# A change to a kernel

A Trainium2 kernel in Tile. Each change is traced through the code before it is run; then its result is given, and at the end why.

## The inputs

From the reference program:

~~~python
kernel_name = 'mk_conv_preact_d4_conv_nchw384_098fb3'
~~~

The reference program's inputs, by name, type and shape:

~~~text
x: float32 [8, 384, 32, 32]
L0_conv_in_proj_w: float32 [1536, 384]
L0_conv_conv_w: float32 [768, 3]
L0_conv_conv_b: float32 [768]
L0_conv_x_proj_w: float32 [56, 768]
L0_conv_dt_proj_w: float32 [768, 24]
L0_conv_dt_proj_b: float32 [768]
L0_conv_A_log: float32 [768, 16]
L0_conv_D: float32 [768]
L0_conv_out_proj_w: float32 [384, 768]
L1_conv_fft_filter: float32 [384, 8, 5]
L1_conv_w_in: float32 [384, 384]
L1_conv_w_dw: float32 [384, 1, 3, 3]
L1_conv_w_out: float32 [384, 192]
L2_conv_ln_w: float32 [384]
L2_conv_ln_b: float32 [384]
L2_conv_in_proj_w: float32 [1536, 384]
L2_conv_conv_w: float32 [768, 3]
L2_conv_conv_b: float32 [768]
L2_conv_x_proj_w: float32 [56, 768]
L2_conv_dt_proj_w: float32 [768, 24]
L2_conv_dt_proj_b: float32 [768]
L2_conv_A_log: float32 [768, 16]
L2_conv_D: float32 [768]
L2_conv_out_proj_w: float32 [384, 768]
L2_conv_mlp_w1: float32 [1536, 384]
L2_conv_mlp_b1: float32 [1536]
L2_conv_mlp_w2: float32 [384, 1536]
L2_conv_mlp_b2: float32 [384]
L3_conv_k: float32 [384, 1, 3, 3]
~~~

## The kernel

This version passes the check below.

~~~python
from collections import deque
from contextlib import ExitStack
import numpy as np
import concourse.bass as bass
import concourse.tile as tile
from concourse import mybir
from concourse._compat import with_exitstack
F32 = mybir.dt.float32
AF = mybir.ActivationFunctionType
ALU = mybir.AluOpType
PSUM = bass.MemoryType.PSUM
DRAM = bass.MemoryType.DRAM
P = 128
B, C, H, W = 8, 384, 32, 32
L = H * W
KC = C // P
DI = 2 * C
ND = DI // P
NS = 16
R = C // 16
DT0 = 2 * NS
RX = DT0 + 1 + R
T = 512
NCH = L // T
FF = 4 * C
NF = FF // P
Q96 = C // 4
PS = 8
GS = C // 32
GN_EPS = 1e-5
LN_EPS = 1e-5
E8 = 8
NSUB = 4
NQ = ND * NSUB
QUADS = [(k, s) for k in range(ND) for s in range(NSUB)]
NH = ND // 2
NEAR = [(k, m) for k in range(KC) for m in range(KC) if abs(k - m) <= 1]
AHEAD = 3
NDT = 7
NBANK = 3
SHARE = {"l0_": ((2, 2, 2, 2), (2, 2, 2, 2)), "l2_": ((2, 2, 2, 2), (2, 2, 2, 2))}
SET_EXP = "natural_log_exp_and_others"
def _flat(ap):
    return ap.rearrange("p a b -> p (a b)")
def _img(ap):
    return ap.rearrange("p (h w) -> p h w", w=W)
WAIT = "wait"
NEXT = "next"
EARLY = "early"
ROOM = {"l0_": (5.2, 3.0), "turn": (6.4, 3.0), "l2_": (6.4, 3.0)}
class Meter:
    def __init__(self, engine, work, key):
        self._engine, self._work, self._key = engine, work, key
    def __getattr__(self, name):
        call = getattr(self._engine, name)
        def counted(out_, *args, **kw):
            columns = 1
            for n in out_.shape[1:]:
                columns *= n
            self._work[self._key] += 0.1 + columns / 830
            return call(out_, *args, **kw)
        return counted
class Jobs:
    def __init__(self, work):
        self.work, self.jobs, self.needs = work, [], {}
        self.room = [0.0, 0.0]
    def add(self, kind, gen, first, last):
        self.jobs.append({"kind": kind, "gen": gen, "first": first, "last": last, "had": [], "got": None})
    def need(self, job):
        past, n = self.needs.get(job["kind"], ()), len(job["had"])
        return past[n] if n < len(past) else (1.0, 0.3)
    def piece(self, job):
        before = list(self.work)
        got = next(job["gen"], self)
        if got is WAIT:
            return False
        took = tuple(x - y for x, y in zip(self.work, before))
        job["had"].append(took)
        self.room = [x - y for x, y in zip(self.room, took)]
        job["got"] = got
        if got is self:
            self.needs[job["kind"]] = job["had"]
            self.jobs.remove(job)
        return True
    def in_order(self):
        return sorted(self.jobs, key=lambda job: job["last"])
    def begin(self, room):
        self.room = [max(min(x, y / 8), -y) + y for x, y in zip(self.room, room)]
        early = [job for job in self.in_order() if job["got"] is EARLY]
        for job in self.jobs:
            if job["got"] is NEXT:
                job["got"] = None
        if early:
            self.piece(early[0])
    def step(self, t, most=None):
        most = most and self.work[0] + most
        went = True
        while went and not (most and self.work[0] >= most):
            went = False
            for job in self.in_order():
                need = self.need(job)
                if job["got"] is None and job["first"] <= t and all(
                    y == 0 or x >= y - 0.1 for x, y in zip(self.room, need)
                ):
                    went = self.piece(job)
                    if went:
                        break
    def until(self, done):
        while not done():
            if not any(self.piece(job) for job in self.in_order()):
                raise RuntimeError("no job goes on")
@with_exitstack
def tile_conv_preact_d4(ctx: ExitStack, tc: tile.TileContext, a: dict, out: bass.AP):
    nc = tc.nc
    ctx.enter_context(tc.manual_schedule())
    const = ctx.enter_context(tc.tile_pool(name="const", bufs=1))
    dram = ctx.enter_context(tc.tile_pool(name="dram", bufs=1, space=DRAM))
    wk = ctx.enter_context(tc.tile_pool(name="wk", bufs=1))
    psg = ctx.enter_context(tc.tile_pool(name="psg", bufs=NBANK, space=PSUM))
    psa = ctx.enter_context(tc.tile_pool(name="psa", bufs=1, space=PSUM))
    psy = ctx.enter_context(tc.tile_pool(name="psy", bufs=1, space=PSUM))
    live = {"ps": 0, "dt": 0, "x": 0, "spm": False}
    work = [0.0, 0.0]
    jobs = Jobs(work)
    vector = Meter(nc.vector, work, 1)
    def mm(out_, lhsT, rhs, start=True, stop=True):
        columns = 1
        for n in rhs.shape[1:]:
            columns *= n
        work[0] += columns / 600
        nc.tensor.matmul(out_, lhsT, rhs, start=start, stop=stop)
    def ps_tile(name):
        while live["ps"] >= NBANK:
            yield WAIT
        live["ps"] += 1
        return psg.tile([P, 512], F32, tag="ps", name=name)
    def ps_done():
        live["ps"] -= 1
    def pipe(units, deep=2):
        flying = []
        units = deque(units)
        while units or flying:
            went = bool(flying)
            for f in list(flying):
                if f["stages"]:
                    f["stages"].popleft()(f["ps"])
                settle(f)
                if not f["stages"]:
                    flying.remove(f)
            if units and live["ps"] < NBANK and len(flying) < deep:
                went = True
                name, stages = units.popleft()
                live["ps"] += 1
                ps = psg.tile([P, 512], F32, tag="ps", name=name)
                stages[0](ps)
                f = {"stages": deque(stages[1:]), "ps": ps, "bank": True}
                settle(f)
                if f["stages"]:
                    flying.append(f)
            if units or flying:
                yield None if went else WAIT
    def settle(f):
        if f["bank"] and (not f["stages"] or f["stages"][0] is None):
            f["bank"] = False
            ps_done()
            if f["stages"]:
                f["stages"].popleft()
    def both(*stages):
        def run(ps):
            for stage in stages:
                stage(ps)
        return run
    act_set = {"now": None}
    def act(out_, in_, func, **kw):
        if func in (AF.Exp, AF.Ln):
            if act_set["now"] != "exp":
                nc.scalar.preload_act_table_set(SET_EXP)
                act_set["now"] = "exp"
        elif func not in (AF.Identity, AF.Copy, AF.Square, AF.Abs):
            act_set["now"] = func
        nc.scalar.activation(out_, in_, func, **kw)
    def exp_again():
        nc.scalar.preload_act_table_set(SET_EXP)
        act_set["now"] = "exp"
    def rsqrt(out_, in_, eps):
        act(out_, in_, AF.Ln, bias=eps)
        act(out_, out_, AF.Exp, scale=-0.5)
    gmat = const.tile([P, len(NEAR), P], F32, name="gmat")
    nc.sync.dma_start(gmat, a["c_group"].rearrange("q p c -> p q c"))
    sely = const.tile([P, NSUB, 32], F32, name="sely")
    nc.sync.dma_start(sely, a["c_sely"])
    selr = const.tile([P, NSUB, P], F32, name="selr")
    nc.sync.dma_start(selr, a["c_selr"])
    one_row = const.tile([RX, 1], F32, name="one_row")
    nc.sync.dma_start(one_row, a["c_one"])
    eps_gn = const.tile([P, 1], F32, name="eps_gn")
    nc.vector.memset(eps_gn, GN_EPS)
    eps_ln = const.tile([P, 1], F32, name="eps_ln")
    nc.vector.memset(eps_ln, LN_EPS)
    eye = const.tile([P, P], F32, name="eye")
    nc.sync.dma_start(eye, a["c_eye"])
    carry = const.tile([P, 4 * NQ], F32, name="carry")
    vec2 = const.tile([P, 48], F32, name="vec2")
    nc.sync.dma_start(vec2, a["l23_vec"])
    ln_w, ln_b, b1, b2 = (
        vec2[:, 0:3], vec2[:, 3:6], vec2[:, 6 : 6 + NF], vec2[:, 18:21],
    )
    dw3 = vec2[:, 21:48].rearrange("p (k t) -> p k t", t=9)
    ln_mean = const.tile([P, P], F32, name="ln_mean")
    nc.vector.memset(ln_mean, 1.0 / C)
    dAs = [psa.tile([P, T], F32, name=f"dA{j}") for j in range(4)]
    x_mid = dram.tile([B, C, L], F32, name="x_mid")
    def group_stats(block, all_read=lambda: None, between=None):
        st = wk.tile([P, KC, 2, 6], F32, tag="st", name="st", bufs=2)
        mv = wk.tile([P, KC, 2], F32, tag="mv", name="mv", bufs=2)
        for h in range(2):
            for k in range(KC):
                v, then = block(h, k)
                vector.bn_stats(st[:, k, h, :], v)
                then()
                if h == 1 and k == KC - 1:
                    all_read()
                yield between
        for k in range(KC):
            vector.bn_aggr(mv[:, k, :], _flat(st[:, k]))
        yield NEXT
        def group_mean(v):
            ps = yield from ps_tile("ps_gn")
            for m in range(KC):
                ks = [k for k, m_ in NEAR if m_ == m]
                for k in ks:
                    mm(
                        ps[:, m : m + 1],
                        gmat[:, NEAR.index((k, m)), :],
                        v[:, k, :],
                        start=k == ks[0],
                        stop=k == ks[-1],
                    )
            return ps[:, 0:KC].unsqueeze(2)
        ps = yield from group_mean(mv[:, :, 0:1])
        nmean = wk.tile([P, KC, 1], F32, tag="gnm", name="gnm", bufs=2)
        act(nmean, ps, AF.Copy, scale=-1.0)
        ps_done()
        dv = wk.tile([P, KC, 1], F32, tag="gdv", name="gdv", bufs=2)
        nc.gpsimd.tensor_add(dv, mv[:, :, 0:1], nmean)
        nc.gpsimd.tensor_mul(dv, dv, dv)
        nc.gpsimd.tensor_add(dv, dv, mv[:, :, 1:2])
        yield NEXT
        ps = yield from group_mean(dv)
        rstd = wk.tile([P, KC, 1], F32, tag="grstd", name="grstd", bufs=3)
        rsqrt(rstd, ps, eps_gn)
        ps_done()
        nbias = wk.tile([P, KC, 1], F32, tag="gnb", name="gnb", bufs=3)
        nc.gpsimd.tensor_mul(nbias, nmean, rstd)
        yield NEXT
        return rstd, nbias
    def group_norm(dst, src, k, stats):
        rstd, nbias = stats
        act(dst, src, AF.Identity, scale=rstd[:, k, :], bias=nbias[:, k, :])
    def load_rows(tile_, src, k=KC):
        nc.sync.dma_start(tile_, src.rearrange("(k p) l -> p k l", k=k))
    def load_mamba(pre):
        w = {}
        w["vec"] = wk.tile([P, ND, 4], F32, tag="w_vec", name="w_vec", bufs=2)
        nc.sync.dma_start(w["vec"], a[pre + "vec"])
        w["A"] = wk.tile([P, 4 * NQ], F32, tag="w_A", name="w_A", bufs=2)
        nc.sync.dma_start(w["A"], a[pre + "A"])
        w["in"] = wk.tile([P, KC, 2 * DI], F32, tag="w_in", name="w_in")
        for k in range(KC):
            nc.sync.dma_start(w["in"][:, k, :], a[pre + "in_proj"][k * P : (k + 1) * P, :])
        w["x"] = wk.tile([P, ND, RX], F32, tag="w_x", name="w_x")
        load_rows(w["x"], a[pre + "x_proj"], ND)
        w["dt"] = wk.tile([RX, DI], F32, tag="w_dt", name="w_dt")
        nc.sync.dma_start(w["dt"][DT0:RX, :], a[pre + "dt_proj"])
        nc.sync.dma_start(w["dt"][0:DT0, 0 : 2 * P], a["c_selbc"])
        act(w["A"], w["A"], AF.Exp)
        vector.tensor_scalar_mul(w["A"], w["A"], -1.0)
        return w
    def load_diagonal(w, pre):
        w["D"] = wk.tile([P, ND, P], F32, tag="w_D", name="w_D")
        nc.sync.dma_start(w["D"], a[pre + "D"].rearrange("d p q -> p d q"))
    def load_out(w, pre):
        w["out"] = wk.tile([P, ND, C], F32, tag="w_out", name="w_out")
        load_rows(w["out"], a[pre + "out_proj"], ND)
    def depthwise(pool, rows, todo):
        taps = [(n, t) for n in range(len(todo)) for t in range(9)]
        def diagonal(q):
            if q < len(taps):
                n, t = taps[q]
                d = pool.tile([P, rows], F32, tag="diag", name="diag", bufs=4)
                act(d[:rows], eye[:rows, :rows], AF.Copy, scale=todo[n][0][:, t : t + 1])
                return d[:rows]
        ready = deque(diagonal(q) for q in range(3))
        yield NEXT
        for q, (n, t) in enumerate(taps):
            if t == 0:
                ps = yield from ps_tile("ps_dw")
            _, window, take = todo[n]
            ready.append(diagonal(q + 3))
            mm(
                _img(ps[:rows]), ready.popleft(), window(t // 3, t % 3), start=t == 0,
                stop=t == 8,
            )
            if t == 8:
                take(ps[:rows])
                ps_done()
            if t % 3 == 2:
                yield
    def load_half(s):
        x = wk.tile([P, KC, T], F32, tag="xf", name="xf")
        load_rows(x, s["src"][s["b"], :, s["c"] * T : (s["c"] + 1) * T])
        return x
    def measure(s):
        blocks = [(h, k) for h in range(2) for k in range(KC)]
        loaded = {}
        def load(q):
            if q < len(blocks):
                h, k = blocks[q]
                x = loaded[h, k] = wk.tile([P, T], F32, tag="spm", name="xk", bufs=2)
                nc.sync.dma_start(
                    x, s["src"][s["b"], k * P : (k + 1) * P, h * T : (h + 1) * T]
                )
        live["spm"] = True
        load(0)
        load(1)
        yield NEXT
        def block(h, k):
            return loaded.pop((h, k)), lambda: load(blocks.index((h, k)) + 2)
        def all_read():
            live["spm"] = False
        s["stats"] = yield from group_stats(block, all_read, NEXT)
    def project(s, d, at):
        def run(ps):
            for k in range(KC):
                mm(
                    ps,
                    s["w"]["in"][:, k, at + d * P : at + (d + 1) * P],
                    s["xn"][:, k, :],
                    start=k == 0,
                    stop=k == KC - 1,
                )
        return run
    def gates(s, h):
        while "normed" not in s or (
            h == 0 and s["n"] > 0 and "half" not in chunks[s["n"] - 1]
        ):
            yield WAIT
        z = s["z", h] = wk.tile([P, NH, T], F32, tag="z", name="z", bufs=2)
        def evict(d):
            return lambda ps: act(z[:, d, :], ps, AF.Copy)
        yield from pipe(
            ("ps_z", [both(project(s, h * NH + d, DI), evict(d))]) for d in range(NH)
        )
        yield EARLY
        act(_flat(z), _flat(z), AF.Silu)
        exp_again()
        s["gates", h] = True
        yield
    def layer_norm(xn):
        ps = yield from ps_tile("ps_ln")
        for k in range(KC):
            mm(ps, ln_mean, xn[:, k, :], start=k == 0, stop=k == KC - 1)
        for k in range(KC):
            vector.tensor_sub(xn[:, k, :], xn[:, k, :], ps)
        ps_done()
        yield NEXT
        while live["spm"]:
            yield WAIT
        ps = yield from ps_tile("ps_lv")
        for k in range(KC):
            sq = wk.tile([P, T], F32, tag="spm", name="sq", bufs=2)
            act(sq, xn[:, k, :], AF.Square)
            mm(ps, ln_mean, sq, start=k == 0, stop=k == KC - 1)
        rsqrt(ps, ps, eps_ln)
        yield
        for k in range(KC):
            vector.scalar_tensor_tensor(
                xn[:, k, :], xn[:, k, :], ln_w[:, k : k + 1], ps, ALU.mult, ALU.mult
            )
        ps_done()
        yield NEXT
        for k in range(KC):
            act(xn[:, k, :], xn[:, k, :], AF.Identity, bias=ln_b[:, k : k + 1])
        yield NEXT
    def front(s):
        c, n = s["c"], s["n"]
        while n > 0 and ("gates", 1) not in chunks[n - 1]:
            yield WAIT
        xn = s["xn"] = load_half(s)
        if n % (B * NCH) == 0:
            layer_w[s["pre"]] = load_mamba(s["pre"])
        w = s["w"] = layer_w[s["pre"]]
        vec = w["vec"]
        yield NEXT
        for k in range(KC):
            group_norm(xn[:, k, :], xn[:, k, :], k, chunks[n - c]["stats"])
        yield NEXT
        if s["pre"] == "l2_":
            yield from layer_norm(xn)
        s["normed"] = True
        while n > 1 and "free" not in chunks[n - 2]:
            yield WAIT
        uh = s["u"] = [wk.tile([P, NH, T], F32, tag="u", name="u", bufs=4) for _ in range(2)]
        u = [uh[d // NH][:, d % NH, :] for d in range(ND)]
        if c < NCH - 1:
            s["xt"] = wk.tile([P, ND, 2], F32, tag="xt", name="xt")
        def tap(d):
            def run(ps):
                act(u[d], ps, AF.Identity, scale=vec[:, d, 2:3], bias=vec[:, d, 3:4])
                if c < NCH - 1:
                    act(s["xt"][:, d, :], ps[:, T - 2 : T], AF.Copy)
            return run
        def taps(d):
            def run(ps):
                for j in (1, 2):
                    vector.scalar_tensor_tensor(
                        u[d][:, j:T], ps[:, 0 : T - j], vec[:, d, 2 - j : 3 - j],
                        u[d][:, j:T], ALU.mult, ALU.add,
                    )
            return run
        yield from pipe(
            ("ps_in", [both(project(s, d, 0), tap(d), taps(d))]) for d in range(ND)
        )
        if c > 0:
            prev = chunks[n - 1]["xt"]
            hal = wk.tile([P, ND, 3], F32, tag="hal", name="hal")
            nc.gpsimd.tensor_mul(
                hal[:, :, 0:2], prev, vec[:, :, 0:1].to_broadcast([P, ND, 2])
            )
            nc.gpsimd.tensor_mul(hal[:, :, 2:3], prev[:, :, 1:2], vec[:, :, 1:2])
            nc.gpsimd.tensor_add(hal[:, :, 0:1], hal[:, :, 0:1], hal[:, :, 2:3])
            for h in range(2):
                nc.gpsimd.tensor_add(
                    uh[h][:, :, 0:2], uh[h][:, :, 0:2], hal[:, h * NH : (h + 1) * NH, 0:2]
                )
        yield EARLY
        for h in range(2):
            act(_flat(uh[h]), _flat(uh[h]), AF.Silu)
        exp_again()
        yield NEXT
        ps = yield from ps_tile("ps_x")
        for d in range(ND):
            mm(ps[:RX, :], w["x"][:, d, :], u[d], start=d == 0, stop=d == ND - 1)
        dbc = wk.tile([RX, T], F32, tag="dbc", name="dbc")
        act(dbc, ps[:RX, :], AF.Identity, bias=one_row)
        ps_done()
        yield NEXT
        bc = s["bc"] = wk.tile([P, 2, T], F32, tag="bc", name="bc", bufs=2)
        s["dt"], s["dud"] = {}, {}
        def spread(j):
            return both(
                lambda ps: mm(ps, w["dt"][0:DT0, j * P : (j + 1) * P], dbc[0:DT0, :]),
                lambda ps: act(bc[:, j, :], ps, AF.Copy),
            )
        def step_dt(d):
            got = {}
            def log(ps):
                mm(ps, w["dt"][DT0:RX, d * P : (d + 1) * P], dbc[DT0:RX, :])
                v = got["m"] = wk.tile([P, T], F32, tag="spm", name="spm", bufs=2)
                act(v, ps, AF.Abs)
                act(v, v, AF.Exp, scale=-1.0)
                act(v, v, AF.Ln, bias=1.0)
            def plus(ps):
                v = s["dt"][d] = wk.tile([P, T], F32, tag="dt", name="dt", bufs=NDT)
                vector.scalar_tensor_tensor(v, ps, 0.0, got["m"], ALU.max, ALU.add)
            def times_u(ps):
                v = got["du"] = wk.tile([P, T], F32, tag="du", name="du", bufs=2)
                nc.gpsimd.tensor_mul(v, s["dt"][d], u[d])
            def spill(ps):
                to = s["dud"][d] = dram.tile(
                    [NSUB * E8, 4, T], F32, tag="dud", name="dud", bufs=2 * ND
                )
                for j in range(4):
                    nc.sync.dma_start(to[:, j, :], got["du"][32 * j : 32 * (j + 1), :])
            return [both(log, plus), None, both(times_u, spill)]
        yield from pipe([("ps_bc", [spread(j)]) for j in range(2)])
        yield
        flying = []
        for d in range(ND):
            while live["dt"] >= NDT or live["spm"]:
                yield WAIT
            live["dt"] += 1
            flying.append(pipe([("ps_dt", step_dt(d))]))
            flying = [f for f in flying if next(f, f) is not f]
            yield NEXT
        while flying:
            flying = [f for f in flying if next(f, f) is not f]
            yield NEXT
    def begin(s, i):
        k, sub = QUADS[i]
        t = s["g", i] = wk.tile([P, 4, T], F32, tag="g", name="g", bufs=AHEAD + 1)
        nc.sync.dma_start(
            _flat(t),
            s["dud"][k][E8 * sub : E8 * (sub + 1)].rearrange("e j t -> e (j t)")
            .unsqueeze(0).to_broadcast([NS, E8, 4 * T]),
        )
    def times(s, i):
        for j in (0, 2):
            g = s["g", i][:, j : j + 2, :]
            nc.gpsimd.tensor_mul(
                g, g, s["bc"][:, 0, :].unsqueeze(1).to_broadcast([P, 2, T])
            )
    def decay(s, i):
        k, sub = QUADS[i]
        for j in range(4):
            rows = slice(32 * j, 32 * (j + 1))
            mm(dAs[j], selr[rows, sub, :], s["dt"][k][rows, :])
        if sub == NSUB - 1:
            live["dt"] -= 1
        for j in range(4):
            act(dAs[j], dAs[j], AF.Exp, scale=s["w"]["A"][:, 4 * i + j : 4 * i + j + 1])
    def scan(s, i):
        g = s["g", i]
        own = SHARE[s["pre"]][s["c"]][i % NSUB]
        for j in range(4):
            q = 4 * i + j
            nc.vector.tensor_tensor_scan(
                dAs[j] if j < own else g[:, j, :],
                dAs[j],
                g[:, j, :],
                0.0 if s["c"] == 0 else carry[:, q : q + 1],
                ALU.mult,
                ALU.add,
            )
            if j < own:
                if s["c"] < NCH - 1:
                    nc.vector.tensor_copy(carry[:, q : q + 1], dAs[j][:, T - 1 : T])
                nc.vector.tensor_mul(g[:, j, :], dAs[j], s["bc"][:, 1, :])
        if s["c"] < NCH - 1:
            nc.vector.tensor_copy(
                carry[:, 4 * i + own : 4 * i + 4].unsqueeze(2), g[:, own:4, T - 1 : T]
            )
        g = g[:, own:4, :]
        nc.gpsimd.tensor_mul(
            g, g, s["bc"][:, 1, :].unsqueeze(1).to_broadcast([P, 4 - own, T])
        )
    def gather(s, i):
        k, sub = QUADS[i]
        if sub == 0:
            s["y", k] = psy.tile([P, T], F32, tag="y", name="y")
        y = s["y", k]
        g = s.pop(("g", i))
        for j in range(4):
            mm(y[32 * j : 32 * (j + 1), :], sely[:, sub, :], g[:, j, :], sub == 0, False)
        if sub == NSUB - 1:
            u = s["u"][k // NH][:, k % NH, :]
            mm(y, s["w"]["D"][:, k, :], u, start=False)
            nc.vector.tensor_mul(u, y, s["z", k // NH][:, k % NH, :])
            if k == NH - 1:
                s["half"] = True
    def out_proj(s):
        while live["x"] == 3 or s["n"] > 0 and "ended" not in chunks[s["n"] - 1]:
            yield WAIT
        live["x"] += 1
        x = s["x"] = wk.tile([P, KC, T], F32, tag="x", name="x", bufs=3)
        load_rows(x, s["src"][s["b"], :, s["c"] * T : (s["c"] + 1) * T])
        last = s["pre"] == "l2_"
        if last:
            while "done" not in chunks[B * NCH - 1]:
                yield WAIT
            if p2 is None:
                open_p2()
            s["weights"] = weights()
            s["t"] = [p2.tile([P, T], F32, tag="t", name="t", bufs=3) for _ in range(KC)]
        def part(m, h):
            def run(ps):
                for d in range(h * NH, (h + 1) * NH):
                    mm(
                        ps, s["w"]["out"][:, d, m * P : (m + 1) * P],
                        s["u"][h][:, d % NH, :], start=d == 0, stop=d == ND - 1,
                    )
            return run
        def stages(m):
            if last:
                return [part(m, 0), both(part(m, 1), lambda ps: act(s["t"][m], ps, AF.Copy))]
            return [
                part(m, 0),
                both(part(m, 1), lambda ps: vector.tensor_add(x[:, m, :], ps, x[:, m, :])),
            ]
        yield from pipe(("ps_out", stages(m)) for m in range(KC))
        s["free"] = True
    def finish(s):
        yield from out_proj(s)
        t = NQ * s["n"]
        if s["n"] == B * NCH - 1:
            load_out(layer_w["l2_"], "l2_")
        if s["pre"] == "l2_":
            yield from mlp(s)
        s["ended"] = True
        if s["pre"] == "l2_":
            if s["c"] == NCH - 1:
                jobs.add("layer3", layer3(s), 0, t + 3 * NQ - 1)
        elif s["c"] == NCH - 1:
            until = 2 * NQ + 3 if s["n"] == B * NCH - 1 else 3 * NQ - 2
            jobs.add("layer1", layer1(s), 0, t + until)
    p2 = None
    ph = ExitStack()
    p1 = ph.enter_context(tc.tile_pool(name="p1", bufs=1))
    w1in = p1.tile([P, KC, C], F32, name="w1in")
    w1out = p1.tile([Q96, 2, C], F32, name="w1out")
    w1dw = p1.tile([Q96, 4, 9], F32, name="w1dw")
    dft = p1.tile([P, P], F32, name="dft")
    idft = p1.tile([P, P], F32, name="idft")
    gain = p1.tile([P, C], F32, name="gain")
    tp = p1.tile([Q96, 4, H + 2, W + 2], F32, name="tp")
    def load_layer1():
        load_rows(w1in, a["l1_w_in"])
        load_rows(w1out, a["l1_w_out"], 2)
        load_rows(w1dw, a["l1_w_dw"], 4)
        nc.sync.dma_start(dft, a["c_dft"])
        nc.sync.dma_start(idft, a["c_idft"])
        filt = p1.tile([40, C], F32, tag="tpix", name="filt", bufs=2)
        spread = p1.tile([40, P], F32, tag="tpix", name="spread", bufs=2)
        nc.sync.dma_start(filt, a["l1_filter"])
        nc.sync.dma_start(spread, a["c_spread"])
        yield
        ps = yield from ps_tile("ps_gain")
        mm(ps[:, :C], spread, filt)
        yield
        vector.tensor_copy(gain, ps[:, :C])
        ps_done()
        nc.gpsimd.memset(tp.rearrange("p k h w -> p (k h w)"), 0.0)
        yield
    def patch_pair(xl, hb, pp):
        got = {}
        def pixels(ps):
            for k in range(KC):
                mm(ps[:, :C], xl[:, k, pp, :], w1in[:, k, :], start=k == 0, stop=k == KC - 1)
            got["t"] = p1.tile([P, C], F32, tag="tpix", name="tpix", bufs=2)
            act(got["t"], ps[:, :C], AF.Copy)
        def frequencies(ps):
            mm(ps[:, :C], dft, got["t"])
        def filtered(ps):
            vector.tensor_mul(got["t"], ps[:, :C], gain)
        def back(ps):
            for j in range(4):
                mm(
                    ps[:Q96, j * P : (j + 1) * P], got["t"][:, j * Q96 : (j + 1) * Q96], idft
                )
            for j in range(4):
                act(
                    tp[:, j, 1 + PS * hb : 1 + PS * (hb + 1),
                       1 + 2 * PS * pp : 1 + 2 * PS * (pp + 1)],
                    ps[:Q96, j * P : (j + 1) * P].rearrange("p (h w) -> p h w", w=2 * PS),
                    AF.Copy,
                )
        return pixels, both(frequencies, filtered), back
    def layer1(s):
        b = s["b"]
        x = [chunks[s["n"] - 1]["x"], s["x"]]
        gn = yield from group_stats(lambda h, k: (x[h][:, k, :], lambda: None))
        for hb in range(H // PS):
            xl = p1.tile([P, KC, 2, P], F32, tag="xl", name="xl")
            for k in range(KC):
                group_norm(
                    xl[:, k].rearrange("p g (h w) -> p h g w", w=2 * PS),
                    x[hb // 2][:, k, hb % 2 * 256 : (hb % 2 + 1) * 256].rearrange(
                        "p (h g w) -> p h g w", g=2, w=2 * PS
                    ),
                    k,
                    gn,
                )
            yield NEXT
            for stages in zip(*(patch_pair(xl, hb, pp) for pp in range(2))):
                yield from pipe(("ps_t", [stage]) for stage in stages)
                yield NEXT
        for hf in range(2):
            gate = p1.tile([Q96, 2, 512], F32, tag="acc", name="gate")
            def some(j):
                def window(dy, dx):
                    return tp[:, j, 16 * hf + dy : 16 * hf + dy + 16, dx : dx + W]
                def take(ps):
                    if j < 2:
                        act(gate[:, j, :], ps, AF.Copy)
                    else:
                        vector.tensor_mul(gate[:, j - 2, :], ps, gate[:, j - 2, :])
                return w1dw[:, j, :], window, take
            yield from depthwise(p1, Q96, [some(j) for j in range(2)])
            yield EARLY
            act(_flat(gate), _flat(gate), AF.Gelu)
            exp_again()
            yield from depthwise(p1, Q96, [some(j) for j in range(2, 4)])
            yield NEXT
            def outward(m):
                def run(ps):
                    for j in range(2):
                        mm(
                            ps, w1out[:, j, m * P : (m + 1) * P], gate[:, j, :],
                            start=j == 0, stop=j == 1,
                        )
                xc = x[hf][:, m, :]
                return [both(run, lambda ps: vector.tensor_add(xc, ps, xc))]
            yield from pipe(("ps_o1", outward(m)) for m in range(KC))
            yield
            rows = slice(hf * 512, (hf + 1) * 512)
            nc.sync.dma_start(x_mid[b, :, rows].rearrange("(k p) l -> p k l", p=P), x[hf])
        live["x"] -= NCH
        s["done"] = True
    TH = T // 2
    NFH = NF // 2
    xp = None
    def open_p2():
        nonlocal p2, xp
        ph.close()
        p2 = ph.enter_context(tc.tile_pool(name="p2", bufs=1))
        xp = p2.tile([P, H + 2, W + 2], F32, name="xp")
        nc.gpsimd.memset(_flat(xp), 0.0)
    def weights():
        parts = [a["l2_mlp_w1"][f : f + 2].rearrange("f p k q -> p f k q") for f in range(0, NF, 2)]
        parts += [
            a["l2_mlp_w2"][m][:, g * NFH : (g + 1) * NFH, :]
            for m in range(KC)
            for g in range(2)
        ]
        parts = deque(parts + parts)
        loaded = deque()
        def more():
            if parts:
                w = p2.tile([P, NFH, P], F32, tag="mw", name="mw", bufs=4)
                part = parts.popleft()
                to = w if len(part.shape) == 3 else w.rearrange("p (f k) q -> p f k q", f=2)
                nc.sync.dma_start(to, part)
                loaded.append(w)
        for _ in range(4):
            more()
        return loaded, more
    def mlp(s):
        x = s["x"]
        loaded, more = s["weights"]
        first = True
        def take():
            nonlocal first
            if not first:
                more()
            first = False
            return loaded.popleft()
        for half in range(2):
            cols = slice(half * TH, (half + 1) * TH)
            h1 = p2.tile([P, NF, TH], F32, tag="h1", name="h1")
            def up(f):
                def run(q):
                    def run_q(ps):
                        if q == 0:
                            now[0] = take()
                        cols_q = slice(q * TH, (q + 1) * TH)
                        for k in range(KC):
                            mm(
                                ps[:, cols_q], now[0][:, q * KC + k, :],
                                s["t"][k][:, cols], start=k == 0, stop=k == KC - 1,
                            )
                        act(
                            h1[:, f + q, :], ps[:, cols_q], AF.Identity,
                            bias=b1[:, f + q : f + q + 1],
                        )
                    return run_q
                now = [None]
                return [run(0), run(1)]
            yield from pipe([("ps_up", up(f)) for f in range(0, NF, 2)], deep=1)
            yield EARLY
            for q in range(2):
                part = _flat(h1[:, q * NFH : (q + 1) * NFH, :])
                act(part, part, AF.Gelu)
            exp_again()
            yield NEXT
            def down(m):
                def sum_up(g, third):
                    def run(ps):
                        if third == 0:
                            now[0] = take()
                        for f in range(third * KC, (third + 1) * KC):
                            mm(
                                ps[:, :TH], now[0][:, f, :], h1[:, g * NFH + f, :],
                                start=g == 0 and f == 0, stop=g == 1 and f == NFH - 1,
                            )
                    return run
                now = [None]
                def add(ps):
                    xc = x[:, m, cols]
                    vector.scalar_tensor_tensor(
                        xc, ps[:, :TH], b2[:, m : m + 1], xc, ALU.add, ALU.add
                    )
                return [sum_up(0, 0), sum_up(0, 1), sum_up(1, 0), both(sum_up(1, 1), add)]
            yield from pipe([("ps_dn", down(m)) for m in range(KC)], deep=1)
    def layer3(s):
        b = s["b"]
        x = [chunks[s["n"] - 1]["x"], s["x"]]
        gn = yield from group_stats(lambda h, k: (x[h][:, k, :], lambda: None))
        for k in range(KC):
            for h in range(2):
                group_norm(
                    xp[:, 1 + 16 * h : 17 + 16 * h, 1 : W + 1], _img(x[h][:, k, :]), k, gn
                )
            for hf in range(2):
                rows = slice(hf * 512, (hf + 1) * 512)
                def window(dy, dx):
                    return xp[:, 16 * hf + dy : 16 * hf + dy + 16, dx : dx + W]
                def take(ps):
                    acc = p2.tile([P, T], F32, tag="acc", name="acc")
                    vector.tensor_add(acc, ps, x[hf][:, k, :])
                    nc.sync.dma_start(out[b, k * P : (k + 1) * P, rows], acc)
                yield from depthwise(p2, P, [(dw3[:, k, :], window, take)])
        live["x"] -= NCH
    layer_w = {}
    chunks = [
        {"pre": pre, "src": src, "b": b, "c": c, "n": (q * B + b) * NCH + c}
        for q, (pre, src) in enumerate((("l0_", a["x"]), ("l2_", x_mid)))
        for b in range(B)
        for c in range(NCH)
    ]
    steps = [(s, i) for s in chunks for i in range(NQ)]
    total = len(steps)
    jobs.add("measure", measure(chunks[0]), 0, 0)
    jobs.add("front0", front(chunks[0]), 0, 0)
    jobs.add("gates", gates(chunks[0], 0), 0, 1)
    jobs.add("load", load_layer1(), 0, 2)
    jobs.until(lambda: ("gates", 0) in chunks[0])
    load_diagonal(layer_w["l0_"], "l0_")
    jobs.until(lambda: not jobs.jobs)
    load_out(layer_w["l0_"], "l0_")
    for t in range(AHEAD):
        begin(*steps[t])
    times(*steps[0])
    decay(*steps[0])
    for t in range(total):
        s, i = steps[t]
        n = s["n"]
        later = chunks[n + 1] if n + 1 < len(chunks) else None
        if i == 0:
            jobs.add("gates", gates(s, 1), t + 1, t + 8)
            if s["c"] == 0 and n + NCH < len(chunks):
                jobs.add("measure", measure(chunks[n + NCH]), t, t + NQ + 4)
            if later:
                jobs.add("front%d" % (later["pre"] == "l2_"), front(later), t + 3, t + 14)
                jobs.add("gates", gates(later, 0), t + 13, t + NQ + 2)
        if i == 3 and n == B * NCH:
            load_diagonal(s["w"], s["pre"])
        if i % (NH * NSUB) == NSUB:
            jobs.until(lambda: ("gates", i // (NH * NSUB)) in s)
        if t + 1 < total:
            times(*steps[t + 1])
        scan(s, i)
        jobs.begin(ROOM["turn" if n == B * NCH else s["pre"]])
        jobs.step(t, 2.0)
        if t > 0:
            p, q = steps[t - 1]
            gather(p, q)
            if q == NQ - 1:
                end = 10 if p["pre"] == "l0_" else 23 if p["c"] == 0 else 16
                jobs.add("end%d" % (p["pre"] == "l2_"), finish(p), t + 1, t + end)
        if t + AHEAD < total:
            p, q = steps[t + AHEAD]
            jobs.until(lambda: p.get("dud", {}).get(QUADS[q][0]))
            begin(p, q)
        jobs.step(t)
        if t + 1 < total:
            decay(*steps[t + 1])
    gather(*steps[-1])
    jobs.add("end1", finish(steps[-1][0]), 0, total)
    jobs.until(lambda: not jobs.jobs)
    ph.close()
def _constants():
    ch = np.arange(C) // GS
    group = (ch[:, None] == ch[None, :]) / GS
    y, x = np.meshgrid(np.arange(PS), np.arange(PS), indexing="ij")
    rows, spread = [], []
    for l in range(PS // 2 + 1):
        for k in range(PS):
            phase = 2 * np.pi * (k * y + l * x) / PS
            own = l in (0, PS // 2)
            if own and k in (0, PS // 2):
                basis = [np.cos(phase) / PS]
            elif own and k > PS // 2:
                continue
            else:
                basis = [np.sqrt(2) * f(phase) / PS for f in (np.cos, np.sin)]
            e = np.zeros((PS, PS // 2 + 1))
            e[k, l] += 0.5 if own else 1.0
            e[-k % PS if own else k, l] += 0.5 if own else 0.0
            for v in basis:
                rows.append(v)
                spread.append(e.reshape(-1))
    basis = np.stack(rows)
    both = np.zeros((2, PS * PS, PS, 2, PS))
    for i in range(2):
        both[i, :, :, i, :] = basis
    both = both.reshape(P, P)
    spread = np.concatenate([np.stack(spread)] * 2)
    selbc = np.zeros((DT0, 2, NS, E8))
    sely = np.zeros((NS, E8, NSUB, 32))
    selr = np.zeros((4, NSUB, E8, NSUB, NS, E8))
    for n in range(NS):
        for j in range(2):
            selbc[j * NS + n, j, n, :] = 1.0
        for e in range(E8):
            for s in range(NSUB):
                sely[n, e, s, E8 * s + e] = 1.0
                selr[:, s, e, s, n, e] = 1.0
    one = np.zeros((RX, 1))
    one[DT0] = 1.0
    f = np.float32
    return {
        "c_group": np.stack(
            [group[k * P : (k + 1) * P, m * P : (m + 1) * P] for k, m in NEAR]
        ).astype(f),
        "c_dft": np.ascontiguousarray(both.T).astype(f),
        "c_idft": both.astype(f),
        "c_spread": np.ascontiguousarray(spread.T).astype(f),
        "c_selbc": selbc.reshape(DT0, 2 * P).astype(f),
        "c_sely": sely.reshape(P, NSUB, 32).astype(f),
        "c_selr": selr.reshape(P, NSUB, P).astype(f),
        "c_one": one.astype(f),
        "c_eye": np.eye(P, dtype=f),
    }
def _blocks(v, p=P):
    v = v.reshape(-1, p, v.shape[1] if v.ndim > 1 else 1)
    return np.ascontiguousarray(v.transpose(1, 0, 2))
def kernel(**inputs):
    import concourse.bacc as bacc
    from concourse.bass_utils import run_bass_kernel_spmd
    g = {k: np.asarray(v) for k, v in inputs.items()}
    def t(v):
        return np.ascontiguousarray(v.T)
    arrays = {"x": np.ascontiguousarray(g["x"].reshape(B, C, L))}
    for n, pre in (("l0_", "L0_conv_"), ("l2_", "L2_conv_")):
        for m in ("in_proj", "out_proj"):
            arrays[n + m] = t(g[f"{pre}{m}_w"])
        xw = g[f"{pre}x_proj_w"]
        arrays[n + "x_proj"] = t(np.concatenate([xw[R:], np.zeros((1, DI), xw.dtype), xw[:R]]))
        arrays[n + "dt_proj"] = np.concatenate(
            [g[f"{pre}dt_proj_b"].reshape(1, DI), t(g[f"{pre}dt_proj_w"])]
        )
        arrays[n + "vec"] = np.concatenate(
            [_blocks(g[pre + m]) for m in ("conv_w", "conv_b")], axis=2
        )
        arrays[n + "D"] = np.stack([np.diag(v) for v in g[pre + "D"].reshape(ND, P)])
        arrays[n + "A"] = np.ascontiguousarray(
            g[pre + "A_log"].reshape(ND, 4, NSUB, E8, NS).transpose(4, 3, 0, 2, 1)
        ).reshape(P, 4 * NQ)
    arrays["l1_w_in"] = t(g["L1_conv_w_in"])
    arrays["l1_w_out"] = t(g["L1_conv_w_out"])
    arrays["l1_w_dw"] = np.ascontiguousarray(g["L1_conv_w_dw"].reshape(C, 9))
    arrays["l1_filter"] = t(g["L1_conv_fft_filter"].reshape(C, 40))
    arrays["l2_mlp_w1"] = np.ascontiguousarray(
        g["L2_conv_mlp_w1"].reshape(NF, P, KC, P).transpose(0, 3, 2, 1)
    )
    arrays["l2_mlp_w2"] = np.ascontiguousarray(
        g["L2_conv_mlp_w2"].reshape(KC, P, NF, P).transpose(0, 3, 2, 1)
    )
    arrays["l23_vec"] = np.concatenate(
        [
            _blocks(v).reshape(P, -1)
            for v in (
                g["L2_conv_ln_w"],
                g["L2_conv_ln_b"],
                g["L2_conv_mlp_b1"],
                g["L2_conv_mlp_b2"],
                g["L3_conv_k"].reshape(C, 9),
            )
        ],
        axis=1,
    )
    arrays.update(_constants())
    nc = bacc.Bacc("TRN2", target_bir_lowering=False, num_devices=1)
    aps = {
        k: nc.dram_tensor(f"in_{k}", v.shape, mybir.dt.from_np(v.dtype), kind="ExternalInput").ap()
        for k, v in arrays.items()
    }
    out = nc.dram_tensor("out_0", (B, C, L), F32, kind="ExternalOutput").ap()
    with tile.TileContext(nc) as tc:
        tile_conv_preact_d4(tc, aps, out)
    r = run_bass_kernel_spmd(nc, [{f"in_{k}": v for k, v in arrays.items()}], core_ids=[0])
    return r.results[0]["out_0"].reshape(B, C, H, W)
~~~

## The check

Each version is built for the chip and then run in the instruction-level simulator with its race detector on. The run must end, and the outputs must be finite and agree with the reference within bounds. A version can fail by a data race, a semaphore race, a deadlock, NaN or inf, wrong values, a read of memory that it has not written, or a refusal by the build. The simulator fills memory that was never written with NaN and refuses most reads of bytes that still belong to an earlier tile. Tile gives a tile its slot at its first write; tiles of one tag take their slots in the order in which the code first writes them, while other ready work may be reordered; a deadlock over slots is found when the kernel is built. The race detector takes semaphore waits and drains, with what follows from them, as order. Queue order serves between TensorE's matmuls and transposes, except in the row-tile case below; on another engine it does not order a compute instruction's write after an earlier compute instruction's read, whatever the distance. It also counts as data races, when nothing orders them, two engines on one PSUM bank and 32-partition quadrant, reads included; two matmuls from different row tiles of one tiling mode into one bank and quadrant; and two Pool instructions in which different Q7 cores both read or both write the same 16 partitions, the cores being counted from each operand's start partition. A wait on an engine's compute instruction covers its earlier compute instructions. Most reads of SBUF or PSUM bytes last written under another tensor's name are refused, padding included.

## Change 1, to the kernel above

~~~diff
--- before.py
+++ after.py
@@ -60,10 +60,13 @@
             self._work[self._key] += 0.1 + columns / 830
             return call(out_, *args, **kw)
         return counted
+WORK={}
+FORCED={}
+CUR=[-1]
 class Jobs:
     def __init__(self, work):
         self.work, self.jobs, self.needs = work, [], {}
-        self.room = [0.0, 0.0]
+        self.room = [0.0, 0.0]; self.cur=0
     def add(self, kind, gen, first, last):
         self.jobs.append({"kind": kind, "gen": gen, "first": first, "last": last, "had": [], "got": None})
     def need(self, job):
@@ -72,6 +75,7 @@
     def piece(self, job):
         before = list(self.work)
         got = next(job["gen"], self)
+        if 192<=self.cur<240 and got is not WAIT: print("J", self.cur//24, self.cur%24, job["kind"], job["last"]-self.cur, 'DONE' if got is self else got, [round(x-y,1) for x,y in zip(self.work,before)], [round(x,1) for x in self.room])
         if got is WAIT:
             return False
         took = tuple(x - y for x, y in zip(self.work, before))
@@ -105,9 +109,11 @@
                     went = self.piece(job)
                     if went:
                         break
-    def until(self, done):
+    def until(self, done, kind=None):
         while not done():
-            if not any(self.piece(job) for job in self.in_order()):
+            FORCED.setdefault(CUR[0],[]).append(kind)
+            late = [job for job in self.in_order() if job["kind"] == kind]
+            if not any(self.piece(job) for job in late + self.in_order()):
                 raise RuntimeError("no job goes on")
 @with_exitstack
 def tile_conv_preact_d4(ctx: ExitStack, tc: tile.TileContext, a: dict, out: bass.AP):
@@ -119,7 +125,7 @@
     psg = ctx.enter_context(tc.tile_pool(name="psg", bufs=NBANK, space=PSUM))
     psa = ctx.enter_context(tc.tile_pool(name="psa", bufs=1, space=PSUM))
     psy = ctx.enter_context(tc.tile_pool(name="psy", bufs=1, space=PSUM))
-    live = {"ps": 0, "dt": 0, "x": 0, "spm": False}
+    live = {"ps": 0, "dt": 0, "x": 0, "spm": 0}
     work = [0.0, 0.0]
     jobs = Jobs(work)
     vector = Meter(nc.vector, work, 1)
@@ -320,14 +326,16 @@
                 nc.sync.dma_start(
                     x, s["src"][s["b"], k * P : (k + 1) * P, h * T : (h + 1) * T]
                 )
-        live["spm"] = True
+        while live["spm"]:
+            yield WAIT
+        live["spm"] = 2
         load(0)
         load(1)
         yield NEXT
         def block(h, k):
             return loaded.pop((h, k)), lambda: load(blocks.index((h, k)) + 2)
         def all_read():
-            live["spm"] = False
+            live["spm"] = 0
         s["stats"] = yield from group_stats(block, all_read, NEXT)
     def project(s, d, at):
         def run(ps):
@@ -384,7 +392,7 @@
         yield NEXT
     def front(s):
         c, n = s["c"], s["n"]
-        while n > 0 and ("gates", 1) not in chunks[n - 1]:
+        while n > 0 and ("gates", 1) not in chunks[n - 1] or "stats" not in chunks[n - c]:
             yield WAIT
         xn = s["xn"] = load_half(s)
         if n % (B * NCH) == 0:
@@ -579,8 +587,8 @@
             ]
         yield from pipe(("ps_out", stages(m)) for m in range(KC))
         s["free"] = True
+        jobs.add("end%d" % last, finish(s), 0, NQ * (s["n"] + 1) + 18)
     def finish(s):
-        yield from out_proj(s)
         t = NQ * s["n"]
         if s["n"] == B * NCH - 1:
             load_out(layer_w["l2_"], "l2_")
@@ -589,10 +597,9 @@
         s["ended"] = True
         if s["pre"] == "l2_":
             if s["c"] == NCH - 1:
-                jobs.add("layer3", layer3(s), 0, t + 3 * NQ - 1)
+                jobs.add("layer3", layer3(s), 0, t + 2 * NQ + 14)
         elif s["c"] == NCH - 1:
-            until = 2 * NQ + 3 if s["n"] == B * NCH - 1 else 3 * NQ - 2
-            jobs.add("layer1", layer1(s), 0, t + until)
+            jobs.add("layer1", layer1(s), 0, t + NQ + 8)
     p2 = None
     ph = ExitStack()
     p1 = ph.enter_context(tc.tile_pool(name="p1", bufs=1))
@@ -823,39 +830,45 @@
     decay(*steps[0])
     for t in range(total):
         s, i = steps[t]
-        n = s["n"]
+        n = s["n"]; CUR[0]=(n,i); jobs.cur=t
         later = chunks[n + 1] if n + 1 < len(chunks) else None
         if i == 0:
-            jobs.add("gates", gates(s, 1), t + 1, t + 8)
+            jobs.add("gates1", gates(s, 1), t + 1, t + 4)
             if s["c"] == 0 and n + NCH < len(chunks):
                 jobs.add("measure", measure(chunks[n + NCH]), t, t + NQ + 4)
             if later:
-                jobs.add("front%d" % (later["pre"] == "l2_"), front(later), t + 3, t + 14)
-                jobs.add("gates", gates(later, 0), t + 13, t + NQ + 2)
+                jobs.add("front%d" % (later["pre"] == "l2_"), front(later), t + 2, t + 6)
+                jobs.add("gates0", gates(later, 0), t + 13, t + NQ - 3)
         if i == 3 and n == B * NCH:
             load_diagonal(s["w"], s["pre"])
         if i % (NH * NSUB) == NSUB:
-            jobs.until(lambda: ("gates", i // (NH * NSUB)) in s)
+            h = i // (NH * NSUB)
+            jobs.until(lambda: ("gates", h) in s, "gates%d" % h)
         if t + 1 < total:
             times(*steps[t + 1])
         scan(s, i)
         jobs.begin(ROOM["turn" if n == B * NCH else s["pre"]])
-        jobs.step(t, 2.0)
+        w0=list(work); jobs.step(t, 2.0); WORK[t]=(work[0]-w0[0],work[1]-w0[1])
         if t > 0:
             p, q = steps[t - 1]
             gather(p, q)
             if q == NQ - 1:
-                end = 10 if p["pre"] == "l0_" else 23 if p["c"] == 0 else 16
-                jobs.add("end%d" % (p["pre"] == "l2_"), finish(p), t + 1, t + end)
+                jobs.add("out%d" % (p["pre"] == "l2_"), out_proj(p), t + 1, t + 3)
         if t + AHEAD < total:
             p, q = steps[t + AHEAD]
-            jobs.until(lambda: p.get("dud", {}).get(QUADS[q][0]))
+            jobs.until(
+                lambda: p.get("dud", {}).get(QUADS[q][0]), "front%d" % (p["pre"] == "l2_")
+            )
             begin(p, q)
-        jobs.step(t)
+        w0=list(work); jobs.step(t); WORK[t]=(WORK[t][0]+work[0]-w0[0],WORK[t][1]+work[1]-w0[1])
         if t + 1 < total:
             decay(*steps[t + 1])
+    for n in range(32):
+      print(n, round(sum(WORK[n*NQ+i][0] for i in range(NQ))), ' '.join(f"{WORK[n*NQ+i][0]:.1f}" for i in range(NQ)))
+      print('    ', round(sum(WORK[n*NQ+i][1] for i in range(NQ))), ' '.join(f"{WORK[n*NQ+i][1]:.1f}" for i in range(NQ)))
+    print("FORCED",{k:(len(v),v[0]) for k,v in FORCED.items()})
     gather(*steps[-1])
-    jobs.add("end1", finish(steps[-1][0]), 0, total)
+    jobs.add("out1", out_proj(steps[-1][0]), 0, total)
     jobs.until(lambda: not jobs.jobs)
     ph.close()
 def _constants():
~~~

### Trace

1. Hunks in order.
   - Module globals `WORK`, `FORCED`, `CUR`, and `self.cur`: host-side Python, no tile.
   - `piece` prints when `192<=self.cur<240`.
   - `until(done, kind)` tries jobs of one kind first.
   - `live["spm"]` becomes 0/2, and `measure` waits while it is set (tag `spm`, 2 slots).
   - `front` also waits for `"stats"` of `chunks[n - c]`.
   - `out_proj` becomes its own job and adds `finish` at its end (tags `x`, `mw`, `t`).
   - New deadlines for layer1, layer3, gates and front; kinds are now `gates0`/`gates1`.
   - Main loop: `CUR`, `WORK` and prints; `out%d` jobs replace `end%d`; the tail adds `out1`.

2. Do the diagnostics run? `WORK[t]` is set after the first `jobs.step` and rewritten after the second, for t = 0..767. The final print reads `n*NQ+i` for n < 32 and NQ = 24, so up to 767. `FORCED[CUR[0]]` uses key -1 at first, then tuples, and a key exists only with a nonempty list, so `v[0]` exists. `WORK[t][0]` is read before that entry is replaced. No instruction is emitted or dropped by these lines.

3. Does `until` with a kind stay sound? `late + self.in_order()` may list a job twice. `any` stops at the first True, so a finished and removed job is not advanced again. A job that yields WAIT returns False, and the same job is only tried once more. When `front` waits, the others still run.

4. Can a preferred front spin, yielding NEXT without progress? In its dt phase it ignores inner WAITs: `flying = [f for f in flying if next(f, f) is not f]` and then `yield NEXT`. That spins if other jobs hold all NBANK = 3 banks.
   Banks held across a yield: `out_proj` stages are two long. Each trip finishes the old unit before starting another, so it holds 1. `mlp` uses `deep=1`, so 1. `depthwise` holds 1.
   `mlp(n-1)` and `out_proj(n)` exclude each other through `"ended" not in chunks[s["n"] - 1]`. Two layer1 or two layer3 jobs would need 4 `x` tiles against 3, and layer 2's `out_proj` waits for `"done"` of chunk 15. The others hold at most 2, so one bank is left. `step_dt` gives its bank back at the `None` after its first stage. No spin.

5. Does the split of `finish` lose an order? Out-projection n=0: `live["x"]` goes to 1, the pipe runs, `free` is set, `jobs.add("end0", ...)`. The next pick of `end0` sets `ended`. For n=1, `out_proj` waits for that, then its `finish` adds layer1.
   `finish` still contains `yield from mlp(s)`, so it is a generator for layer 0 too. `"end%d" % last` formats a bool as 0 or 1. Adding a job while `piece` runs only appends to the list, and the loops walk sorted copies.
   At n=15 `load_out` runs in `finish`, after all three out-projections were emitted. Chunk 16 cannot project outward before `ended` of 15, so `w_out` (1 slot) changes owner after its last reader. At the tail, `out1` adds `end1`, which adds layer3, and `until(lambda: not jobs.jobs)` drains all three.

6. Are `mw` and `t` safe with `mlp` in a later job? `weights()` queues 24 parts and loads 4; `take` consumes 24 over two halves. The next chunk's `weights()` and `t` tiles come after `ended`, hence after the last use. Only the gap between `out_proj` and `mlp` grows, and nobody else allocates those tags.

7. Front's new wait. Precedence gives `(n > 0 and no gates1) or no stats`. At start, `measure(chunks[0])` sorts before `front`, and chunk 0's stats come first. For chunk 1, n-c = 0. For chunk 16, `measure(chunks[16])` is added at chunk 14. `measure` waits only on `spm` and a bank, never on `front`. No cycle.

8. Does `measure` wait on itself or on `front`? Only `measure` sets `live["spm"]`, and `all_read` clears it. Consecutive measures are added 48 steps apart. A dt step frees its spm tile in the piece that writes it (`both(log, plus)`), and `layer_norm` emits each `sq` and its reader together. So at `load(0)`, `load(1)` both slots have all their readers emitted. A late dt piece would need to have been starved of a bank, which step 4 excludes.

9. Is `x_mid` written before it is measured? Batch 0 is read from chunk 14 on. `live["x"]` of 3 forces layer1(b) to finish before the out-projection of chunk 2b+3 begins, so batch 0 is long stored. Batch 7 is measured from chunk 28; `open_p2` for chunk 16 already needed `"done"` of chunk 15.

10. Earlier starts against slots.
    - `z` (2 slots): `gates1` is added at i=0. `until` ignores `first`, but at i=0 the only `until` follows `gather(p, q)` of the previous chunk's last quad, which reads the old upper half. `gates0` still waits for `"half"`.
    - `u` (4 slots): `while n > 1 and "free" not in chunks[n - 2]` is kept.
    - `xf` (1 slot): `front` waits for `gates1` of the chunk before. `gates0` of that chunk has an earlier deadline and is forced at i=4.
    - `x` (3 slots): the count is unchanged.
    - `dt`: `live["dt"] >= NDT` is unchanged.
    - `grstd` (3 slots): current pair, next pair and one layer job, three at most.

11. Risk: `front(16)` reloads `w_dt` and `w_x` (1 slot each) and every front rewrites `dbc`. Could `front(15)` still need them? `front(16)` needs `gates1` of 15, which cannot end before about i=2 of chunk 15. `front(15)` has deadline 14·24+6, the lowest of the jobs then pending, and emits one dt piece per step. Its d=5 needs `k=4` of chunk 14 released near i=18, so on the usual pace it ends near i=21. A slow `measure` holding `spm` could push it to about i=4 of chunk 15, where the overlap would become a slot deadlock. But measure pieces need only vector room (about 0.1 of 3.0) and have been allowed since i=0, so they should be over before the dt phase. The room arithmetic cannot be run in full on paper; this stays open, though unlikely.

12. The forced gates: `h = i // 12`, i=4 gives 0 and i=16 gives 1. The names match the kinds added, except the startup job `gates`, finished before the loop. The gather of quad 3 (i=4) and quad 15 (i=16) comes after the `until`. Activation tables: each Silu or Gelu group is followed by `exp_again()` in the same piece, so reordering pieces cannot leave a wrong set tracked.

13. Weighing. Arithmetic, shapes and operands are unchanged; only the emission order moves, and every order that matters is guarded by a flag. The riskiest access is the `w_dt`/`dbc` reuse by the next front; the line nearest to closing it is `("gates", 1) not in chunks[n - 1]`, helped by the earlier deadline `t + 6`. The remaining failure would be a slot deadlock at build. Forecast: the version passes.

Verdict before the run: it passes the check (chance of passing: 77 in 100).

### Result

The version deadlocked.

~~~text
DeadlockException: Deadlock detected!
Tile dbc_4341 (needed by I-4342, InstActivation from kernel.py::187) is waiting for a slot of tag 'dbc' (without tag= or offset=, a tile's tag is its name) of pool 'wk' (bufs=1); all of that tag's slots are held by dbc_4022.
If the tiles on a line above must be live at the same time, raise bufs= for their tag or give some of them another tag.
  line 982, in kernel: with tile.TileContext(nc) as tc:
~~~

## Trying a fix

Step 11 found this: dbc_4341, written by I-4342, is a later front's tile, and dbc_4022 is an earlier one's, in the only slot. The message names no chunks. A repair must hold each front until its predecessor has emitted every dt step; waiting at entry also protects `w_dt` and `w_x`.

~~~diff
--- before.py
+++ after.py
@@ -393,5 +393,7 @@
     def front(s):
         c, n = s["c"], s["n"]
-        while n > 0 and ("gates", 1) not in chunks[n - 1] or "stats" not in chunks[n - c]:
+        while n > 0 and (
+            ("gates", 1) not in chunks[n - 1] or "fed" not in chunks[n - 1]
+        ) or "stats" not in chunks[n - c]:
             yield WAIT
         xn = s["xn"] = load_half(s)
@@ -495,4 +497,5 @@
             flying = [f for f in flying if next(f, f) is not f]
             yield NEXT
+        s["fed"] = True
     def begin(s, i):
         k, sub = QUADS[i]
~~~

`fed` is set only after the last dt piece, so every matmul that reads the old `dbc` is emitted before the next front starts. The new wait closes no cycle: the older front needs only dt slots freed by `decay`, a bank, and a `measure` that never waits for a front. A late front is forced by `until`. The remaining risk is a second fault in the reordered jobs, hidden because the build stopped at this one. Chance of passing: 80 in 100.

The patched version passed the check.

The run confirms that the entry wait cures the fault for the check; nothing was run on a chip. "A repair must hold each front" is too strong: holding the `dbc` write is enough for that tag, so the overlap of the next load, norm and projection is given up. The forecast's "needs only" is false: an unfinished front may also wait for `"gates"`, `"stats"` or `"free"`.

## Why change 1 failed

With one slot and each engine's order fixed by `tc.manual_schedule()`, the next first write of `dbc` is sure of its slot if it comes after every read of the old tile in the written order; written before such a read it can deadlock, since Tile's release of a tile depends on all its accessors and an instruction that has to wait holds up everything written after it on its engine, which that read may need. The original kernel also had one slot and no flag for it; it passed, so its pacing (`t + 3`, `t + 14` and the rest) most likely kept each new `dbc` write behind the older front's reads. In change 1 a later front's `dbc` write came before an earlier front's last dt matmul.

On a chip. The build stops while the instructions are being ordered, so no program exists and nothing reaches a chip.

The trace in hindsight. Step 11 reached the right place and let it go: it asked about front(15) and front(16) alone, and set the risk aside on a guess that measure pieces "should be over". That guess passes over the deadline of `measure`, `t + NQ + 4`, which lies behind the front's `t + 6`, so that `measure` can be served late.

Step 3 passed over one way to overtake. It noted that a waiting job is tried once more and that the others still run, but not that `late` takes all jobs of the kind, and that two `front0` jobs can be live. If the older one yields WAIT on `live["spm"]`, `any` can advance the younger one before `measure`, without any test of room. Whether the failing fronts met this, and in which chunks, is not printed.

Step 4 likewise counts with one front: its list of banks held across a yield leaves out `ps_lv`, which `layer_norm` keeps over a `yield`. With a younger front in layer 2 the others could hold three banks, not two. The last sentence of step 8 rests on the same count. In the patched version two fronts no longer overlap, which closes this too.

Step 13 says that every order that matters is guarded by a flag, but none covered `dbc`: its quoted `("gates", 1)` line says nothing of the older front's dt loop. In the patched version `fed` is awaited before `load_mamba` as well, so it also covers the `w_dt` reuse that step 11 named.

To carry over. When deadlines or job preferences of interleaved generators change, check for each tag of N slots that at the first write of a tile fewer than N earlier tiles of the tag still have a use to be written; with one slot, that the last use of a tile is written before the first write of the next. A flag set after that use and awaited before that write makes it certain; a pace that usually keeps them apart does not.
